# A change to a kernel

A Trainium2 kernel in raw Bass. Each change is traced through the code before it is run; then its result is given, and at the end why.

## The inputs

From the reference program:

~~~python
kernel_name = 'mk_decoder_postln_d1_seqx_r4_9ef18f'
~~~

The reference program's inputs, by name, type and shape:

~~~text
x: float32 [16, 128, 256]
ctx_1024: float32 [16, 128, 256]
L0_attn_wq_lin: float32 [256, 256]
L0_attn_bq_lin: float32 [256]
L0_attn_wk_lin: float32 [256, 256]
L0_attn_bk_lin: float32 [256]
L0_attn_wv_lin: float32 [256, 256]
L0_attn_bv_lin: float32 [256]
L0_attn_wq_loc: float32 [256, 256]
L0_attn_bq_loc: float32 [256]
L0_attn_wk_loc: float32 [256, 256]
L0_attn_bk_loc: float32 [256]
L0_attn_wv_loc: float32 [256, 256]
L0_attn_bv_loc: float32 [256]
L0_attn_wo: float32 [256, 256]
L0_attn_bo: float32 [256]
L0_attn_wg1: float32 [768, 256]
L0_attn_bg1: float32 [256]
L0_attn_wg2: float32 [256, 256]
L0_attn_bg2: float32 [256]
L0_attn_rel_bias: float32 [129, 16]
L0_attn_ln_g: float32 [256]
L0_attn_ln_b: float32 [256]
L0_xattn_Wq: float32 [256, 256]
L0_xattn_Wk: float32 [256, 256]
L0_xattn_Wv: float32 [256, 256]
L0_xattn_Wo: float32 [256, 256]
L0_ffn_router_weight: float32 [32, 256]
L0_ffn_router_bias: float32 [32]
L0_ffn_gate_w: float32 [32, 128, 256]
L0_ffn_up_w: float32 [32, 128, 256]
L0_ffn_down_w: float32 [32, 256, 128]
L0_ffn_shared_gate_w: float32 [256, 256]
L0_ffn_shared_up_w: float32 [256, 256]
L0_ffn_shared_down_w: float32 [256, 256]
~~~

## The kernel

This version passes the check below. Parts that the changes do not touch are left out, as marked.

~~~python
from contextlib import ExitStack
import concourse.bass as bass
import numpy as np
from concourse import mybir
F32 = mybir.dt.float32
F16 = mybir.dt.float16
ALU = mybir.AluOpType
ACT = mybir.ActivationFunctionType
AX_X = mybir.AxisListType.X
U32 = mybir.dt.uint32
P = 128
D = 256
KT = D // P
NB = 16
# ... lines 15 to 20 left out
NE = 32
NGRP = 4
EG = NE // NGRP
TOPK = 4
# ... lines 25 to 30 stand in the diff
BLOCKS = CAP // P
NDEST = NB * P * TOPK
RW = D + 2
# ... lines 34 to 38 left out
TAB_STEPS = 19
# ... lines 40 to 44 left out
C_SG, C_SU, C_SD = 1024, 1280, 1536
# ... lines 46 to 53 left out
W_PIECES = [(0, c * WCHUNK, WCHUNK) for c in (*FIRST_PIECES, *range(NPROJ, W1COLS // WCHUNK))] + [(1, c, 228) for c in range(0, W2COLS, 228)]
# ... lines 55 to 58 left out
def wait(eng, sem, value):
    if not isinstance(value, int) or value > 0:
        eng.wait_ge(sem, value)
def live(n, count=NB):
    return 0 <= n < count
def unrolled(lag, step, count=NB):
# ... lines 65 to 72 stand in the diff
            k = order.index(use) if use in order else 0
            while use in order and i + k // len(order) >= 0:
# ... lines 75 to 81 stand in the diff
    es = ExitStack()
    with es:
        def sb(name, shape, dt=F32, st=es):
            return st.enter_context(nc.sbuf_tensor(name, shape, dt))
        stage_sems = []
        def sem(name):
            stage_sems.append(nc.alloc_semaphore(name=name))
            return stage_sems[-1]
        banks = [es.enter_context(nc.psum_tensor(f"bank{i}", [P, 512], F32)) for i in range(8)]
        xs = sb("xs", [P, NB, D])
# ... lines 92 to 98 left out
        padrow = sb("padrow", [P, RW], U32)
# ... lines 100 to 110 left out
        x_rows = nc.dram_tensor("x_rows", ((NE * BLOCKS + 1) * P, RW), U32, kind="Internal").ap()
# ... lines 112 to 115 left out
        with ExitStack() as st:
# ... lines 117 to 123 left out
            rows = s1("rows", [P, 4 * D])
# ... lines 125 to 179 left out
            LAGS = {"T": 0, "Z2": 8, "P0": 5, "PJ3": 4, "P1": 5, "Z1": 7, "S0": 4, "S1": 4, "P2": 5, "KV0": 5, "KV1": 5, "P3": 5,
                    "TT": 6, "PJ5": 3, "PJ1": 3, "NUM": 5, "WO": 10, "PJ4": 2, "S2": 4, "S3": 4, "PJ2": 3}
            ORDERS = [["PJ3", "S1", "S2"],
# ... lines 183 to 212 left out
            with nc.Block() as block:
                @block.sync
                def _(sp):
                    def piece(c):
                        t, col, width = W_PIECES[c]
# ... lines 218 to 238 left out
                def _(pool):
# ... lines 240 to 248 left out
                    def low_part(c):
                        t, col, width = W_PIECES[c]
# ... lines 251 to 364 left out
                def _(act):
                    def high_part(c):
                        t, col, width = W_PIECES[c]
                        act.wait_ge(w_in[c % WB], 16 * (c // WB + 1))
                        act.activation(w_parts[0][t][:, :, col:col + width], wst[:, c % WB, :, 0:width], ACT.Copy).then_inc(w_hi_done, 1)
                    for c in range(3):
                        t, col, width = W_PIECES[c]
# ... lines 372 to 420 left out
                    def exps(n, g):
                        if live(n):
                            act.wait_ge(sc_part[g], (GH - 1) * (n + 1))
                            act.wait_ge(sc_rd[g], n + 1)
                            for j in range(GH):
                                done = act.activation(sc[:, g, j], sc[:, g, j], ACT.Exp, bias=mn[:, n % 2, g, j:j + 1], scale=-1.0)
# ... lines 427 to 494 left out
                def _(dve):
                    def low_part(c):
                        t, col, width = W_PIECES[c]
# ... lines 498 to 627 left out
                    def x1(n):
# ... lines 629 to 661 left out
                def _(pe):
# ... lines 663 to 665 left out
                    def scores(n, g):
                        if live(n):
# ... lines 668 to 673 left out
                            for m in range(KT):
                                for t, (qq, kk) in enumerate(((q_hi, k_hi), (q_hi, k_lo), (q_lo, k_hi))):
                                    for j in (g, g + 1):
                                        r = slice(32 * j, 32 * j + 32)
                                        done = pe.matmul(sc_bank[j][:, m * 2 * P:(m + 1) * 2 * P], qq[r, s, m],
# ... lines 679 to 759 left out
                    def gate1(n):
                        if live(n):
# ... lines 762 to 766 left out
                            for m in range(KT):
                                t = 0
                                for w, hp in ((w_hi, 0), (w_lo, 0), (w_hi, 1)):
                                    for k in range(6):
                                        part = (lwT_hi, lwT_lo)[hp][:, s, k] if k < 4 else hT[:, n, hp, k - 4]
                                        col = C_WG1 + (k // 2) * D + m * P
# ... lines 773 to 829 left out
        c.sem, c.banks, c.x_rows, c.y_rows = sem, banks, x_rows, y_rows
        c.xs, c.xT, c.w_hi, c.w_lo = xs, hT, w2_hi, w2_lo
        c.ident, c.par, c.neghalf = ident, par, neghalf
        c.tri, c.rbias = sb("tri", [P, P]), sb("rbias", [P, NE])
        c.ones = sb("ones", [P, P])
        c.we_hi, c.we_lo = ([sb(f"{name}{j}", [P, 1 + j // 4, NE * EI], F16) for j in range(5)] for name in ("we_hi", "we_lo"))
        c.first, c.count = sb("first", [P, NE]), sb("count", [P, NE])
# ... lines 837 to 842 stand in the diff
        nc.clear_and_free_semaphores(stage_sems[kept:])
        nc.all_engine_barrier()
        expert_layer(nc, c, consts, out)
class Shared:
    pass
def chain(eng, sem, per, n):
    done = [0]
    def link(instruction):
        done[0] += 1
        instruction.then_inc(sem, 1)
        eng.wait_ge(sem, per * n + done[0])
# ... lines 854 to 857 left out
def cross_attention(nc, c, ctx_t, experts, consts, rbias_d, out):
    sem, banks, xs, w_hi, w_lo, ident, par, neghalf = c.sem, c.banks, c.xs, c.w_hi, c.w_lo, c.ident, c.par, c.neghalf
    ctx_tiles = ctx_t.rearrange("(k p) (b t) -> p k b t", p=P, t=P)
    shared = c
    with ExitStack() as st:
        def s2(name, shape, dt=F32):
            return st.enter_context(nc.sbuf_tensor(name, shape, dt))
# ... lines 865 to 872 stand in the diff
        xk_lo = s2("xk_lo", [P, 2, KT, 2, P], F16)
        xv_hi = s2("xv_hi", [P, 2, NH, HD + 1], F16)
        xv_lo = s2("xv_lo", [P, 2, NH, HD + 1], F16)
# ... lines 876 to 884 left out
        xmv = s2("xmv", [P, 2, 2])
        xvar = s2("xvar", [P, 2, 1])
        xrstd = s2("xrstd", [P, 2, 1])
# ... lines 888 to 907 stand in the diff
            return room[u][:, 0:D].rearrange("p (k t) -> p k t", k=KT)
        def of_heads(u):
            return room[u][:, 0:D].rearrange("p (h d) -> p h d", h=NH)
# ... lines 911 to 914 left out
        rows4 = s2("rows4", [P, RR, TOPK, RW], U32)
# ... lines 916 to 958 left out
        def pair(parts, piece, n):
            return parts[piece][:, :, 2 * n * EI:(2 * n + 2) * EI]
        def arrived(piece):
# ... lines 962 to 967 stand in the diff
                sp.dma_start(shared.tri[:], consts[:, P:2 * P]).then_inc(rc_in, 16)
                sp.dma_start(shared.first[:], consts[:, 2 * P:2 * P + NE]).then_inc(rc_in, 16)
                sp.dma_start(dest_f[:].rearrange("p n k -> p (n k)"), consts[:, 2 * P + 2 * NE + 1:]).then_inc(rc_in, 16)
                sp.dma_start(shared.rbias[:], rbias_d.rearrange("(a n) -> a n", a=1).broadcast_to([P, NE])).then_inc(rc_in, 16)
                def context(n):
                    if live(n):
                        wait(sp, clo_r, n - 1)
                        sp.dma_start(cst[:, n % 2], ctx_tiles[:, :, n]).then_inc(ctx_in[n % 2], 16)
                def expert(n, k):
                    if live(n):
                        wait(sp, we_lo_done[k], len(PIECES[k]) * n)
                        sp.dma_start(east[:, k], experts[:, n, k]).then_inc(we_in[k], 16)
                def spread_rows(n):
                    if live(n):
                        q = n % RR
                        sp.wait_ge(xhl_lo, n + 1)
                        wait(sp, shared.scattered[q], 16 * TOPK * (n // RR))
                        sp.dma_start(rows4[:, q, :, 0:D], xhl[:, n % 4].bitcast(U32).rearrange("p s d -> p (s d)").unsqueeze(1).to_broadcast([P, TOPK, D])
                                     ).then_inc(spread[q], 16)
                for i in range(NB + 7):
                    expert(i - 2, 0)
# ... lines 989 to 994 stand in the diff
                             (grep[:], PAD), (cand[:, :, NE:], PAD), (crep[:], PAD)):
                    pool.memset(t, v).then_inc(ones_set, 1)
                def c_low(n):
                    if live(n):
                        pool.wait_ge(chi_r, n + 1)
                        wait(pool, filled["XPK"], n - 1)
                        wait(pool, filled["XPV"], n - 1)
                        pool.tensor_tensor(c_lo[:, n % 2], cst[:, n % 2], c_hi[:, n % 2], ALU.subtract).then_inc(clo_r, 1)
                def x1_low(n):
                    if live(n):
                        pool.wait_ge(x1hi_r, n + 1)
                        pool.tensor_tensor(x1[:, n % 2, 1], xs[:, n], x1[:, n % 2, 0], ALU.subtract).then_inc(x1lo_r, 1)
# ... lines 1007 to 1012 left out
                def ao_low(n):
                    if live(n):
                        pool.wait_ge(aohi_r, n + 1)
                        pool.tensor_tensor(aox[:, n % 2, 1], ao[:, n % 2], aox[:, n % 2, 0], ALU.subtract).then_inc(aolo_r, 1)
                def pow_(n):
                    if live(n):
# ... lines 1019 to 1021 left out
                        pool.tensor_scalar(xvar[:, s], xmv[:, s, 1:2], LN_EPS, None, ALU.add).then_inc(xln_var, 1)
                        pool.wait_ge(xln_var, n + 1)
                        pool.tensor_tensor(xrstd[:, s], xvar[:, s], neghalf[:], ALU.pow).then_inc(xln_rstd, 1)
                def xhl_low(n):
                    if live(n):
                        pool.wait_ge(xhl_hi, n + 1)
                        pool.tensor_tensor(xhl[:, n % 4, 1], xs[:, n], xhl[:, n % 4, 0], ALU.subtract).then_inc(xhl_lo, 1)
# ... lines 1029 to 1050 left out
            def _(act):
# ... lines 1052 to 1078 left out
                def xq_high(n):
                    if live(n):
                        act.wait_ge(filled["XPQ"], n + 1)
                        wait(act, xsc_ps[NG - 1], n - 1)
                        act.activation(xq_hi[:, n % 2], features("XPQ"), ACT.Copy, scale=-QK_SCALE).then_inc(xqhi_r, 1)
                def xv_high(n):
                    if live(n):
                        act.wait_ge(filled["XPV"], n + 1)
                        wait(act, xpv_ps, NG * (n - 1))
                        act.activation(xv_hi[:, n % 2, :, 0:HD], of_heads("XPV"), ACT.Copy).then_inc(xvhi_r, 1)
                def exps(n, g):
                    if live(n):
                        act.wait_ge(xmn_r[g], n + 1)
                        wait(act, xpT_ps[g], n)
                        for j in range(GH):
                            done = act.activation(scx[:, g, j], sc_bank[g][:, j * P:(j + 1) * P], ACT.Exp, bias=mnx[:, n % 2, g, j:j + 1],
                                                  scale=-1.0)
                        done.then_inc(xsc_exp[g], 1)
                def pT_high(n, g):
                    if live(n):
                        act.wait_ge(xpT_ps[g], n + 1)
                        wait(act, xpv_ps, NG * n + g - 1)
                        act.activation(pTx_hi[:, g % 2], pT_bank[g][:].rearrange("p (h k) -> p h k", h=GH), ACT.Copy).then_inc(xpThi_r[g], 1)
                def ao_high(n):
                    if live(n):
                        act.wait_ge(xpv_rd, n + 1)
                        wait(act, filled["XT2"], n - 1)
                        act.activation(aox[:, n % 2, 0], ao[:, n % 2], ACT.Copy).then_inc(aohi_r, 1)
                def aT_(n):
                    if live(n):
                        act.wait_ge(filled["XT2"], n + 1)
                        wait(act, filled["XWO"], n - 1)
                        act.activation(aT[:, n % 2], flipped("XT2"), ACT.Copy).then_inc(emptied["XT2"], 1)
                def xhl_high(n):
                    if live(n):
# ... lines 1114 to 1116 left out
                        act.activation(xhl[:, n % 4, 0], xs[:, n], ACT.Copy).then_inc(xhl_hi, 1)
                def x2T_(n):
                    if live(n):
                        act.wait_ge(filled["TX"], n + 1)
                        act.activation(shared.xT[:, n], flipped("TX"), ACT.Copy).then_inc(emptied["TX"], 1)
                def logits_exp(n):
                    if live(n):
# ... lines 1124 to 1132 stand in the diff
                    aT_(i - 6)
                    x1_high(i)
                    logits_exp(i - 7)
# ... lines 1136 to 1141 left out
                    pT_high(i - 4, 0)
                    xhl_high(i - 6)
                    pT_high(i - 4, 1)
# ... lines 1145 to 1151 stand in the diff
                dve.wait_ge(ones_set, 7)
                dve.tensor_copy(shared.count[:], shared.first[:]).then_inc(count_set, 1)
                dve.wait_ge(count_set, 1)
# ... lines 1155 to 1159 left out
                def p_low(n, g):
                    if live(n):
                        dve.wait_ge(xpThi_r[g], n + 1)
                        wait(dve, xpv_ps, NG * n + g - 1)
                        dve.tensor_tensor(pTx_lo[:, g % 2], pT_bank[g][:].rearrange("p (h k) -> p h k", h=GH), pTx_hi[:, g % 2],
                                          ALU.subtract).then_inc(xpT_rd[g], 1)
                def xk_low(n):
                    if live(n):
                        wait(dve, xsc_ps[NG - 1], n - 1)
                        dve.wait_ge(xkhi_r, 2 * (n + 1))
                        for b in range(2):
                            dve.scalar_tensor_tensor(xk_lo[:, n % 2, :, b], features("XPK"), par[:, b:b + 1], xk_hi[:, n % 2, :, b],
                                                     ALU.mult, ALU.subtract).then_inc(emptied["XPK"], 1)
                def xq_low(n):
                    if live(n):
                        dve.wait_ge(xqhi_r, n + 1)
                        dve.scalar_tensor_tensor(xq_lo[:, n % 2], features("XPQ"), -QK_SCALE, xq_hi[:, n % 2], ALU.mult, ALU.subtract
                                                 ).then_inc(emptied["XPQ"], 1)
                def xv_low(n):
                    if live(n):
                        dve.wait_ge(xvhi_r, n + 1)
                        dve.tensor_tensor(xv_lo[:, n % 2, :, 0:HD], of_heads("XPV"), xv_hi[:, n % 2, :, 0:HD], ALU.subtract).then_inc(emptied["XPV"], 1)
# ... lines 1182 to 1186 left out
                def ao_(n):
                    if live(n):
                        dve.wait_ge(xpv_rec, n + 1)
                        wait(dve, aolo_r, n - 1)
                        dve.tensor_tensor(ao[:, n % 2].rearrange("p (h d) -> p h d", h=NH), o_heads[:, :, 0:HD],
                                          rsx[:, n % 2].unsqueeze(2).to_broadcast([P, NH, HD]), ALU.mult).then_inc(xpv_rd, 1)
# ... lines 1193 to 1205 left out
                        dve.tensor_scalar(xs[:, n], room["XWO"][:, 0:D], xmv[:, s, 0:1], xrstd[:, s], ALU.subtract, ALU.mult).then_inc(x2_ready, 1)
# ... lines 1207 to 1252 left out
                def places(n):
                    if live(n):
# ... lines 1255 to 1258 left out
                        dve.tensor_tensor(shared.count[:], room["CN"][:, NE:2 * NE], shared.count[:], ALU.add).then_inc(emptied["CN"], 1)
                        link(dve.tensor_tensor(ykey[:, s], slots[:, s], selc[:, s], ALU.mult))
                        dve.wait_ge(emptied["CN"], n + 1)
                def slots_(n):
                    if live(n):
# ... lines 1264 to 1266 left out
                        link(dve.tensor_scalar(slot_ix[:, n], y8[:, s, 0:TOPK], -1.0, None, ALU.add))
                        wait(dve, shared.scattered[z], 16 * TOPK * (n // RR))
                        link(dve.tensor_copy(rows4[:, z, :, D:D + 1], dest_f[:, n].unsqueeze(2)))
                def payload(n):
                    if live(n):
                        s, z = n % 2, n % RR
                        link = chain(dve, pay_step, PAY_STEPS, n)
                        link(dve.tensor_tensor(wpick[:, s], ykey[:, s].unsqueeze(1).to_broadcast([P, TOPK, NE]),
# ... lines 1275 to 1289 stand in the diff
                    slots_(i - 5)
                    mins(i - 1, 2)
                    groups(i - 4)
# ... lines 1293 to 1302 left out
            def _(pe):
# ... lines 1304 to 1306 left out
                W = (w_hi, w_lo)
                C = (c_hi, c_lo)
                def products(u, lhs, rhs, tiles, width, first=True):
                    for m in range(tiles):
                        t = 0
                        for x_, y_ in ((0, 0), (0, 1), (1, 0)):
                            for k in range(KT):
                                last = pe.matmul(room[u][:, m * width:(m + 1) * width], lhs(x_, k, m), rhs(y_, k, m),
                                                 start=first and t == 0, stop=t == 5)
                                t += 1
                    last.then_inc(filled[u], 1)
# ... lines 1318 to 1322 left out
                def x1_T(n):
                    if live(n):
                        wait_turn(pe, "XT", n)
# ... lines 1326 to 1342 left out
                def scores(n, g):
                    if live(n):
# ... lines 1345 to 1349 left out
                        for m in range(KT):
                            for t, (qq, kk) in enumerate(((xq_hi, xk_hi), (xq_hi, xk_lo), (xq_lo, xk_hi))):
                                for j in (g, g + 1):
                                    r = slice(32 * j, 32 * j + 32)
                                    done = pe.matmul(sc_bank[j][:, m * 2 * P:(m + 1) * 2 * P], qq[r, s, m],
# ... lines 1355 to 1376 left out
                def ao_T(n):
                    if live(n):
                        wait_turn(pe, "XT2", n)
                        pe.wait_ge(aolo_r, n + 1)
                        flip("XT2", aox[:, n % 2])
                def out_proj(n):
                    if live(n):
                        wait_turn(pe, "XWO", n)
                        pe.wait_ge(emptied["XT2"], n + 1)
# ... lines 1386 to 1392 left out
                def logits(n):
                    if live(n):
# ... lines 1395 to 1397 left out
                        for x_, y_ in ((0, 0), (0, 1), (1, 0)):
                            for k in range(KT):
                                last = pe.matmul(room["LG"][:, 0:NE], shared.xT[:, n, x_, k], W[y_][:, k, C_RT:C_RT + NE], start=t == 0, stop=t == 5)
                                t += 1
                        last.then_inc(filled["LG"], 1)
                def counts(n):
                    if live(n):
                        wait_turn(pe, "CN", n)
# ... lines 1406 to 1412 stand in the diff
                    ao_T(i - 5)
                    weighted(i - 4, 1)
                    transposed(i - 4, 3)
                    counts(i - 7)
                    logits(i - 6)
                    out_proj(i - 5)
                    scores(i - 3, 2)
                    weighted(i - 4, 2)
# ... lines 1421 to 1437 stand in the diff
    REGS = 16
    L_GT, L_GU, L_SILU, L_HI, L_DN, L_YO = 2, 4, 6, 7, 9, 10
    LAG3 = L_YO
    YS = 4
    with ExitStack() as st:
        def s3(name, shape, dt=F32):
            return st.enter_context(nc.sbuf_tensor(name, shape, dt))
        known = s3("known", [P, 1 + NE])
# ... lines 1446 to 1450 left out
        ntile = s3("ntile", [P, NE])
        cums = s3("cums", [P, 2, PADC + NE])
        after = s3("after", [P, NE])
        taken = s3("taken", [P, NE])
        used = s3("used", [P, 1])
        block = s3("block", [P, 1])
        owner = s3("owner", [P, 1])
# ... lines 1458 to 1473 stand in the diff
            eh_hi = s3t("eh_hi", [P, U, EI], F16)
            eh_lo = s3t("eh_lo", [P, U, EI], F16)
        yg = s3("yg", [P, YS, TOPK * D])
        ypair = s3("ypair", [P, 2, 2 * D])
        yquad = s3("yquad", [P, 2, D])
        ysum = s3("ysum", [P, 4, D])
        fin = s3("fin", [P, 4, D])
        fstats = s3("fstats", [P, 2, 6])
        fmv = s3("fmv", [P, 4, 2])
        fvar = s3("fvar", [P, 2, 1])
# ... lines 1484 to 1493 stand in the diff
        dn_ps, yo_r = sem("dn_ps"), sem("yo_r")
        stored = [sem(f"stored{k}") for k in range(YO)]
        y_in = [sem(f"y_in{k}") for k in range(YS)]
# ... lines 1497 to 1503 stand in the diff
        def xg_word(dt, q, w):
            return xg[:, q, D + w:D + w + 1].bitcast(dt)
        with nc.Block() as block_:
# ... lines 1507 to 1523 stand in the diff
                        sp.wait_ge(tab_ready, 2)
                    if n >= NE and n % REGS == 0:
                        _, rows = nc.values_load_multi_w_load_instructions(
                            tile_row[0:1, n - NE:n - NE + REGS], engines=[mybir.EngineType.SP], min_val=0, max_val=NE * CAP,
                            skip_runtime_bounds_check_because="the table's rows are at most NE * CAP")
                    if n >= G:
                        m = n - G
                        sp.wait_ge(stored[m % YO], 16 * (m // YO + 1))
                    sp.dma_start(xg[:, n % G], c.x_rows[bass.ds(rows[n % REGS] if n >= NE else rows[n], P), :]).then_inc(gathered[n % G], 16)
                for q in range(YO):
                    sp.wait_ge(stored[q], 16 * NT // YO)
                for n in range(NB):
                    wait(sp, pair_r, n - YS + 1)
                    sp.dma_start(yg[:, n % YS], c.y_rows[n * P * TOPK:(n + 1) * P * TOPK, :].rearrange("(p k) d -> p (k d)", k=TOPK)
                                 ).then_inc(y_in[n % YS], 16)
                for p in range(4):
                    sp.wait_ge(sent[p], 16 * NB // 4)
            @block_.gpsimd
            def _(pool):
# ... lines 1543 to 1547 left out
                def final(i, p, h):
                    n = i
                    if live(n):
                        pool.wait_ge(y_in[n % YS], 16 * (n // YS + 1))
                        wait(pool, quad_r, n - 1)
                        pool.tensor_tensor(ypair[:, n % 2], yg[:, n % YS, 0:2 * D], yg[:, n % YS, 2 * D:4 * D], ALU.add).then_inc(pair_r, 1)
                    n = i - 2
                    if live(n):
                        pool.wait_ge(f_var, n + 1)
                        wait(pool, fin_r, n - 1)
                        pool.tensor_tensor(frstd[:, n % 2], fvar[:, n % 2], neghalf[:], ALU.pow).then_inc(f_rstd, 1)
# ... lines 1559 to 1574 stand in the diff
                        act.wait_ge(gt_ps, n + 1)
                        wait(act, gu_ps, n - U + 1)
                        act.activation(gT[:, n % U], GT_BANK[n % len(GT_BANK)], ACT.Copy).then_inc(gt_r, 1)
                    n = i - L_HI
                    if live(n, NT):
                        act.wait_ge(eh_r, n + 1)
                        wait(act, dn_ps, n - U + 1)
                        act.activation(eh_hi[:, n % U], eh[:, n % U], ACT.Copy).then_inc(ehhi_r, 1)
                    n = i - L_SILU
                    if live(n, NT):
                        act.wait_ge(gu_ps, n + 1)
                        wait(act, eh_r, n - U + 1)
                        act.activation(eg[:, n % U], GU_BANK[n % len(GU_BANK)][:, 0:EI], ACT.Silu).then_inc(eg_r, 1)
                unrolled(LAG3, tile, NT)
                for n in range(NB):
                    act.wait_ge(fin_r, n + 1)
# ... lines 1591 to 1597 stand in the diff
                dve.wait_ge(pads, 1)
                link(dve.tensor_scalar(thr[:], known[:, 2:1 + NB], float(P), None, ALU.mult))
                link(dve.tensor_tensor(over[:], cnt[:].unsqueeze(2).to_broadcast([P, NE, NB - 1]),
                                       thr[:].unsqueeze(1).to_broadcast([P, NE, NB - 1]), ALU.is_gt))
                link(dve.tensor_reduce(ntile[:], over[:], AX_X, ALU.add))
# ... lines 1603 to 1611 left out
                link(dve.scalar_tensor_tensor(taken[:], after[:], 1.0, ntile[:], ALU.mult, ALU.mult, accum_out=used[:]))
                link(dve.scalar_tensor_tensor(block[:], owner[:], float(BLOCKS), place, ALU.mult, ALU.add))
                link(dve.tensor_tensor(block[:], block[:], used[:], ALU.subtract))
                link(dve.tensor_scalar(block[:], block[:], 1.0, float(NE * BLOCKS), ALU.add, ALU.min))
                link(dve.tensor_scalar(owner[:], owner[:], float(NE - 1), None, ALU.min))
                link(dve.tensor_scalar(diag[:, 0], ident[:], owner[:], None, ALU.mult))
                link(dve.tensor_scalar(diag[:, 1], ident[:], block[:], None, ALU.mult))
# ... lines 1619 to 1642 stand in the diff
                        dve.wait_ge(dn_ps, n + 1)
                        wait(dve, stored[n % YO], 16 * (n // YO))
                        dve.tensor_scalar(yo[:, n % YO], DN_BANK[n % 2][:, 0:D], xg_word(F32, n % G, 1), None, ALU.mult).then_inc(yo_r, 1)
                    n = i - L_HI
                    if live(n, NT):
                        dve.wait_ge(ehhi_r, n + 1)
                        wait(dve, dn_ps, n - U + 1)
                        dve.tensor_tensor(eh_lo[:, n % U], eh[:, n % U], eh_hi[:, n % U], ALU.subtract).then_inc(ehlo_r, 1)
                    n = i - L_SILU
                    if live(n, NT):
                        dve.wait_ge(eg_r, n + 1)
                        wait(dve, ehlo_r, n - U + 1)
                        dve.tensor_tensor(eh[:, n % U], GU_BANK[n % len(GU_BANK)][:, EI:2 * EI], eg[:, n % U], ALU.mult).then_inc(eh_r, 1)
                unrolled(LAG3, tile, NT)
                def final(i, p, h):
                    n = i
                    if live(n):
                        dve.wait_ge(pair_r, n + 1)
                        wait(dve, ysum_r, n - 1)
                        dve.tensor_tensor(yquad[:, n % 2], ypair[:, n % 2, 0:D], ypair[:, n % 2, D:2 * D], ALU.add).then_inc(quad_r, 1)
                        dve.wait_ge(quad_r, n + 1)
                        wait(dve, fin_r, n - 3)
                        dve.tensor_tensor(ysum[:, n % 4], yquad[:, n % 2], xs[:, n], ALU.add).then_inc(ysum_r, 1)
# ... lines 1666 to 1672 left out
                        dve.tensor_scalar(fvar[:, p], fmv[:, n % 4, 1:2], LN_EPS, None, ALU.add).then_inc(f_var, 1)
# ... lines 1674 to 1681 left out
            def _(pe):
                def products(o, lhs, rhs, tiles, width):
                    for m in range(tiles):
                        t = 0
                        for x_, y_ in ((0, 0), (0, 1), (1, 0)):
                            for k in range(KT):
                                done = pe.matmul(o[:, m * width:(m + 1) * width], lhs(x_, k, m), rhs(y_, k, m),
# ... lines 1689 to 1713 stand in the diff
                    if live(n, NT):
                        if n == NE:
                            pe.wait_ge(tab_ready, 2)
                        if n >= NE and n % REGS == 0:
                            _, values = nc.values_load_multi_w_load_instructions(
                                tile_e[0:1, n - NE:n - NE + REGS], engines=[mybir.EngineType.PE], min_val=0, max_val=(NE - 1) * EI,
                                skip_runtime_bounds_check_because="the table's values are at most (NE - 1) * EI")
                            owners.extend(values)
                        e = owners[n]
                        pe.wait_ge(gt_r, n + 1)
                        wait(pe, eh_r, n - len(GU_BANK) + 1)
                        products(GU_BANK[n % len(GU_BANK)], lambda s_, k, m: E[s_][m * KT + k][:, 0, bass.ds(e, EI)], lambda s_, k, m: gT[:, n % U, s_, k], 2, P).then_inc(gu_ps, 1)
                    n = i
                    if live(n, NT):
                        pe.wait_ge(gathered[n % G], 16 * (n // G + 1))
                        wait(pe, gt_r, n - len(GT_BANK) + 1)
                        for part in range(2):
                            for k in range(KT):
                                done = pe.transpose(GT_BANK[n % len(GT_BANK)][:, part, k], xg[:].bitcast(F16)[:, n % G, (part * KT + k) * P:(part * KT + k + 1) * P],
                                                    c.ident16[:])
                        done.then_inc(gt_ps, 1)
                    n = i - L_DN
                    if live(n, NT):
                        e = owners[n]
                        H = (eh_hi, eh_lo)
                        pe.wait_ge(ehlo_r, n + 1)
                        wait(pe, yo_r, n - 1)
                        for t, (x_, y_) in enumerate(((0, 0), (0, 1), (1, 0))):
                            done = pe.matmul(DN_BANK[n % 2][:, 0:D].rearrange("p (h w) -> p h w", h=2), H[x_][:, n % U], E[y_][4][:, :, bass.ds(e, EI)],
                                             start=t == 0, stop=t == 2)
                        done.then_inc(dn_ps, 1)
                unrolled(LAG3, tile, NT)
def kernel(**inp):
# ... lines 1747 to 1772 left out
    eye, earlier = np.eye(P, dtype=np.float32), (place[:, None] < place[None]).astype(np.float32)
# ... lines 1774 to 1784 left out
~~~

## The check

Each version is built for the chip and then run in the instruction-level simulator with its race detector on. The run must end, and the outputs must be finite and agree with the reference within bounds. A version can fail by a data race, a semaphore race, a deadlock, NaN or inf, wrong values, a read of memory that it has not written, or a refusal by the build. The simulator fills memory that was never written with NaN and refuses most reads of bytes that still belong to an earlier tile. The race detector takes semaphore waits and drains, with what follows from them, as order. Queue order serves between TensorE's matmuls and transposes, except in the row-tile case below; on another engine it does not order a compute instruction's write after an earlier compute instruction's read, whatever the distance. It also counts as data races, when nothing orders them, two engines on one PSUM bank and 32-partition quadrant, reads included; two matmuls from different row tiles of one tiling mode into one bank and quadrant; and two Pool instructions in which different Q7 cores both read or both write the same 16 partitions, the cores being counted from each operand's start partition. A wait on an engine's compute instruction covers its earlier compute instructions. Most reads of SBUF or PSUM bytes last written under another tensor's name are refused, padding included.

## Change 1, to the kernel above

~~~diff
--- before.py
+++ after.py
@@ -25,6 +25,8 @@
 EI = 128
 EW = 6 * EI
 PIECES = ((0, 1, 2), (3, 4))
+NCH = NB // 2
+FIRST_SH = 17
 ROUTE_SCALE = 2.5
 NT = NB * TOPK + NE
 CAP = NB * P + P
@@ -65,8 +67,8 @@
     for i in range(count + lag):
         step(i, i % 2, i // 2)
 class Turns:
-    def __init__(self, orders, lags, reads, emptied):
-        self.orders, self.lags, self.reads, self.emptied = orders, lags, reads, emptied
+    def __init__(self, orders, lags, reads, emptied, counts={}):
+        self.orders, self.lags, self.reads, self.emptied, self.counts = orders, lags, reads, emptied, counts
     def wait(self, pe, use, n):
         i = n + self.lags[use]
         for order in self.orders:
@@ -75,7 +77,7 @@
                 k -= 1
                 prev = order[k % len(order)]
                 tile = i + k // len(order) - self.lags[prev]
-                if 0 <= tile < NB:
+                if 0 <= tile < self.counts.get(prev, NB):
                     pe.wait_ge(self.emptied[prev], self.reads.get(prev, 1) * (tile + 1))
                     break
 def decoder_kernel(nc, x, ctx_t, wcat, vecs, rowvecs, rel_bias, consts, masks, experts, rbias_d, out):
@@ -837,6 +839,7 @@
         c.ident16 = sb("ident16", [P, P], F16)
         c.padrow, c.padded = padrow, padded
         c.scattered = [sem(f"scattered{k}") for k in range(RR)]
+        c.fill_row, c.fill_r, c.filled = sb("fill_row", [P, NE], U32), sem("fill_r"), sem("filled")
         kept = len(stage_sems)
         cross_attention(nc, c, ctx_t, experts, consts, rbias_d, out)
         nc.all_engine_barrier()
@@ -865,8 +868,12 @@
         cst = s2("cst", [P, 2, KT, P])
         c_hi = s2("c_hi", [P, 2, KT, P], F16)
         c_lo = s2("c_lo", [P, 2, KT, P], F16)
-        x1 = s2("x1", [P, 2, 2, D], F16)
-        x1T = s2("x1T", [P, 2, 2, KT, P], F16)
+        with ExitStack() as to_queries:
+            x1 = to_queries.enter_context(nc.sbuf_tensor("x1", [P, 2, 2, D], F16))
+            x1T = to_queries.enter_context(nc.sbuf_tensor("x1T", [P, 2, 2, KT, P], F16))
+        shid = s2("shid", [P, 2, KT, P])
+        sh_hi = s2("sh_hi", [P, 2, KT, P], F16)
+        sh_lo = s2("sh_lo", [P, 2, KT, P], F16)
         xq_hi = s2("xq_hi", [P, 2, KT, P], F16)
         xq_lo = s2("xq_lo", [P, 2, KT, P], F16)
         xk_hi = s2("xk_hi", [P, 2, KT, 2, P], F16)
@@ -888,20 +895,23 @@
         o_bank, shared_banks = banks[4], banks[0:4] + banks[5:8]
         o_heads = o_bank[:, 0:NH * (HD + 1)].rearrange("p (h d) -> p h d", h=NH)
         LAGS = {"TX": 6, "XPV": 3, "S0": 3, "S1": 3, "XT2": 5, "P3": 4, "CN": 7, "LG": 6, "XWO": 5, "S2": 3, "S3": 3, "P1": 3,
-                "XT": 0, "P0": 3, "XPK": 2, "P2": 3, "XPQ": 1}
+                "XT": 0, "P0": 3, "XPK": 2, "P2": 3, "XPQ": 1, "GU0": FIRST_SH, "GU1": FIRST_SH, "SD": FIRST_SH + 1}
         ORDERS = [["TX", "CN", "P0"],
                   ["S2", "P2"],
                   ["XPV", "LG", "S3"],
                   ["P3", "P1"],
-                  ["S1", "XT"],
-                  ["XT2", "XWO", "XPQ"],
-                  ["S0", "XPK"]]
+                  ["S1", "XT", "GU0"],
+                  ["XT2", "XWO", "XPQ", "GU1"],
+                  ["S0", "XPK", "SD"]]
         room = {u: shared_banks[[u in order for order in ORDERS].index(True)] for u in LAGS}
         sc_bank, pT_bank = [room[f"S{g}"] for g in range(NG)], [room[f"P{g}"] for g in range(NG)]
         x2_ready = sem("x2_ready")
         filled = {u: sem(f"xps_{u}") for u in LAGS}
         emptied = {u: x2_ready if u == "XWO" else sem(f"xrd_{u}") for u in LAGS}
-        wait_turn = Turns(ORDERS, LAGS, {"XPK": 2}, emptied).wait
+        wait_turn = Turns(ORDERS, LAGS, {"XPK": 2, "GU0": 2, "GU1": 2}, emptied, {"GU0": NCH, "GU1": NCH, "SD": NCH}).wait
+        shhi_r, shlo_r = sem("shhi_r"), sem("shlo_r")
+        def gate_up(b, j):
+            return room[f"GU{b}"][:, j * D:(j + 1) * D].rearrange("p (k t) -> p k t", k=KT)
         def flipped(u):
             return room[u][:].bitcast(F16)[:, 0:2 * D].rearrange("p (s k t) -> p s k t", s=2, k=KT)
         def features(u):
@@ -962,6 +972,13 @@
             k = int(piece >= len(PIECES[0]))
             at = 2 * EI * (piece - k * len(PIECES[0]))
             return east[:, k, at:at + 2 * EI * (1 + piece // 4)].rearrange("p (h w) -> p h w", w=2 * EI)
+        def pad_rows(eng, kind, part):
+            eng.wait_ge(shared.fill_r, 1)
+            _, rows = nc.values_load_multi_w_load_instructions(
+                shared.fill_row[0:1, part * NE // 2:(part + 1) * NE // 2], engines=[kind], min_val=0, max_val=NE * CAP - P,
+                skip_runtime_bounds_check_because="an expert's rows start at a multiple of CAP and are at most CAP - P")
+            for v in rows:
+                eng.dma_start(shared.x_rows[bass.ds(v, P), :], shared.padrow[:]).then_inc(shared.filled, 16)
         with nc.Block() as block:
             @block.sync
             def _(sp):
@@ -989,6 +1006,7 @@
                     spread_rows(i - 7)
                     expert(i - 4, 1)
                     context(i)
+                pad_rows(sp, mybir.EngineType.SP, 0)
             @block.gpsimd
             def _(pool):
                 for t, v in ((xv_hi[:, :, :, HD:HD + 1], 1.0), (xv_lo[:, :, :, HD:HD + 1], 0.0), (shared.ones[:], 1.0), (gsum[:, :, NGRP:], PAD),
@@ -1124,9 +1142,21 @@
                         act.wait_ge(filled["LG"], n + 1)
                         wait(act, score_step, SCORE_STEPS * (n - 2) + 1)
                         act.activation(rt_e[:, n % 2], room["LG"][:, 0:NE], ACT.Exp, scale=-1.0).then_inc(emptied["LG"], 1)
-                for i in range(NB + 7):
+                def sh_gate(n, b):
+                    if live(n, NCH):
+                        act.wait_ge(filled[f"GU{b}"], n + 1)
+                        wait(act, shlo_r, n)
+                        act.activation(shid[:, b], gate_up(b, 0), ACT.Silu).then_inc(emptied[f"GU{b}"], 1)
+                def sh_high(n):
+                    if live(n, NCH):
+                        act.wait_ge(emptied["GU0"], 2 * (n + 1))
+                        act.wait_ge(emptied["GU1"], 2 * (n + 1))
+                        wait(act, filled["SD"], n)
+                        act.activation(sh_hi[:], shid[:], ACT.Copy).then_inc(shhi_r, 1)
+                for i in range(NB + 11):
                     ao_high(i - 6)
                     pT_high(i - 5, 2)
+                    sh_high(i - FIRST_SH - 2)
                     xv_high(i - 4)
                     we_high(i - 4, 0)
                     x2T_(i - 7)
@@ -1145,7 +1175,10 @@
                     xk_high(i - 3)
                     exps(i - 4, 3)
                     x1T_(i - 1)
+                    sh_gate(i - FIRST_SH - 1, 0)
                     xq_high(i - 2)
+                    sh_gate(i - FIRST_SH - 1, 1)
+                pad_rows(act, mybir.EngineType.Activation, 1)
             @block.vector
             def _(dve):
                 dve.wait_ge(rc_in, 64)
@@ -1275,15 +1308,35 @@
                                                y8[:, s, 0:TOPK].unsqueeze(2).to_broadcast([P, TOPK, NE]), ALU.is_equal))
                         link(dve.tensor_tensor(wpick[:, s], wpick[:, s], wt[:, s].unsqueeze(1).to_broadcast([P, TOPK, NE]), ALU.mult))
                         link(dve.tensor_reduce(rows4[:, z].bitcast(F32)[:, :, D + 1], wpick[:, s], AX_X, ALU.add))
-                for i in range(NB + 5):
+                def sh_mult(n, b):
+                    if live(n, NCH):
+                        dve.wait_ge(emptied[f"GU{b}"], 2 * n + 1)
+                        dve.tensor_tensor(shid[:, b], gate_up(b, 1), shid[:, b], ALU.mult).then_inc(emptied[f"GU{b}"], 1)
+                def sh_low(n):
+                    if live(n, NCH):
+                        dve.wait_ge(shhi_r, n + 1)
+                        wait(dve, filled["SD"], n)
+                        dve.tensor_tensor(sh_lo[:], shid[:], sh_hi[:], ALU.subtract).then_inc(shlo_r, 1)
+                def sh_add(n):
+                    if live(n, NCH):
+                        dve.wait_ge(filled["SD"], n + 1)
+                        dve.tensor_tensor(xs[:, 2 * n:2 * n + 2], room["SD"][:].rearrange("p (b d) -> p b d", b=2), xs[:, 2 * n:2 * n + 2], ALU.add
+                                          ).then_inc(emptied["SD"], 1)
+                for i in range(NB + 9):
                     chosen(i - 5)
+                    sh_mult(i - FIRST_SH + 1, 0)
                     xq_low(i)
                     p_low(i - 2, 2)
+                    sh_mult(i - FIRST_SH + 1, 1)
                     xv_low(i - 1)
+                    sh_add(i - FIRST_SH)
                     mins(i - 1, 1)
                     weights(i - 5)
                     places(i - 5)
+                    if i == NB + 4:
+                        dve.tensor_scalar(shared.fill_row[:], shared.count[:], -1.0, None, ALU.add).then_inc(shared.fill_r, 1)
                     mins(i - 1, 0)
+                    sh_low(i - FIRST_SH + 1)
                     scores_(i - 4)
                     st(i - 3)
                     p_low(i - 2, 3)
@@ -1406,7 +1459,25 @@
                         pe.wait_ge(mask_step, MASK_STEPS * (n + 1))
                         pe.matmul(room["CN"][:, 0:NE], shared.tri[:], selc[:, n % 2], start=True, stop=True)
                         pe.matmul(room["CN"][:, NE:2 * NE], shared.ones[:], selc[:, n % 2], start=True, stop=True).then_inc(filled["CN"], 1)
-                for i in range(NB + 7):
+                def sh_in(n, b):
+                    if live(n, NCH):
+                        wait_turn(pe, f"GU{b}", n)
+                        for j, col in enumerate((C_SG, C_SU)):
+                            for m in range(KT):
+                                t = 0
+                                for x_, y_ in ((0, 0), (1, 0), (0, 1)):
+                                    for k in range(KT):
+                                        done = pe.matmul(gate_up(b, j)[:, m], W[x_][:, k, col + m * P:col + (m + 1) * P], shared.xT[:, 2 * n + b, y_, k],
+                                                         start=t == 0, stop=t == 5)
+                                        t += 1
+                        done.then_inc(filled[f"GU{b}"], 1)
+                def sh_out(n):
+                    if live(n, NCH):
+                        H = (sh_hi, sh_lo)
+                        wait_turn(pe, "SD", n)
+                        pe.wait_ge(shlo_r, n + 1)
+                        products("SD", lambda s, k, m: H[s][:, m, k], lambda s, k, m: W[s][:, k, C_SD:C_SD + D], 2, D)
+                for i in range(NB + 10):
                     x2_T(i - 6)
                     v_proj(i - 3)
                     scores(i - 3, 0)
@@ -1421,17 +1492,17 @@
                     weighted(i - 4, 3)
                     transposed(i - 3, 1)
                     x1_T(i)
+                    sh_in(i - FIRST_SH, 0)
                     transposed(i - 3, 0)
                     k_proj(i - 2)
+                    sh_out(i - FIRST_SH - 1)
                     transposed(i - 3, 2)
                     q_proj(i - 1)
+                    sh_in(i - FIRST_SH, 1)
                     weighted(i - 3, 0)
 def expert_layer(nc, c, consts, out):
     sem, banks, xs, W, ident, neghalf = c.sem, c.banks, c.xs, (c.w_hi, c.w_lo), c.ident, c.neghalf
     E = (c.we_hi, c.we_lo)
-    CT = 2
-    NCH = NB // CT
-    CW = CT * P
     U = 6
     G = 20
     YO = 8
@@ -1458,16 +1529,11 @@
         diag = s3("diag", [P, 2, P])
         tile_e = s3("tile_e", [P, P], U32)
         tile_row = s3("tile_row", [P, P], U32)
-        fill_row = s3("fill_row", [P, NE], U32)
         with ExitStack() as before_tail:
             def s3t(name, shape, dt=F32):
                 return before_tail.enter_context(nc.sbuf_tensor(name, shape, dt))
             xg = s3t("xg", [P, G, RW], U32)
             yo = s3t("yo", [P, YO, D])
-            sgate = s3t("sgate", [P, 2, KT, CW])
-            shid = s3t("shid", [P, 2, KT, CW])
-            sh_hi = s3t("sh_hi", [P, 2, KT, CW], F16)
-            sh_lo = s3t("sh_lo", [P, 2, KT, CW], F16)
             gT = s3t("gT", [P, U, 2, KT, P], F16)
             eg = s3t("eg", [P, U, EI])
             eh = s3t("eh", [P, U, EI])
@@ -1484,10 +1550,7 @@
         frstd = s3("frstd", [P, 2, 1])
         k_in = sem("k_in")
         pads = sem("pads")
-        fill_r, filled = sem("fill_r"), sem("filled")
         tab_step, tab_ps, tab_ready = sem("tab_step"), sem("tab_ps"), sem("tab_ready")
-        sg_ps, su_ps, sd_ps = sem("sg_ps"), sem("su_ps"), sem("sd_ps")
-        sg_r, shid_r, shhi_r, shlo_r, sacc_r = sem("sg_r"), sem("shid_r"), sem("shhi_r"), sem("shlo_r"), sem("sacc_r")
         gathered = [sem(f"gathered{k}") for k in range(G)]
         gt_ps, gt_r = sem("gt_ps"), sem("gt_r")
         gu_ps, eg_r, eh_r, ehhi_r, ehlo_r = sem("gu_ps"), sem("eg_r"), sem("eh_r"), sem("ehhi_r"), sem("ehlo_r")
@@ -1497,7 +1560,6 @@
         pair_r, quad_r, ysum_r = sem("pair_r"), sem("quad_r"), sem("ysum_r")
         f_stat, f_mv, f_var, f_rstd, fin_r = sem("f_stat"), sem("f_mv"), sem("f_var"), sem("f_rstd"), sem("fin_r")
         sent = [sem(f"sent{k}") for k in range(4)]
-        G_BANK, U_BANK, D_BANK = banks[0:2], banks[2:4], banks[4:6]
         TAB_BANK = banks[5]
         GT_BANK = [b[:].bitcast(F16)[:, 0:2 * D].rearrange("p (s k t) -> p s k t", s=2, k=KT) for b in banks[5:8]]
         GU_BANK, DN_BANK = banks[0:3], banks[3:5]
@@ -1507,17 +1569,10 @@
             @block_.sync
             def _(sp):
                 sp.dma_start(known[:], consts[:, 2 * P + NE:2 * P + 2 * NE + 1]).then_inc(k_in, 16)
-                sp.wait_ge(fill_r, 1)
-                for half_ in range(2):
-                    _, rows = nc.values_load_multi_w_load_instructions(
-                        fill_row[0:1, half_ * NE // 2:(half_ + 1) * NE // 2], engines=[mybir.EngineType.SP], min_val=0, max_val=NE * CAP - P,
-                        skip_runtime_bounds_check_because="an expert's rows start at a multiple of CAP and are at most CAP - P")
-                    for v in rows:
-                        sp.dma_start(c.x_rows[bass.ds(v, P), :], c.padrow[:]).then_inc(filled, 16)
                 for q in range(RR):
                     sp.wait_ge(c.scattered[q], 16 * TOPK * len(range(q, NB, RR)))
                 sp.wait_ge(c.padded, 16)
-                sp.wait_ge(filled, 16 * NE)
+                sp.wait_ge(c.filled, 16 * NE)
                 rows = [e * CAP for e in range(NE)]
                 for n in range(NT):
                     if n == NE:
@@ -1559,16 +1614,6 @@
                 unrolled(2, final)
             @block_.scalar
             def _(act):
-                def shared_chunk(i, p, h):
-                    n = i
-                    if live(n, NCH):
-                        act.wait_ge(sg_ps, n + 1)
-                        wait(act, shid_r, n - 1)
-                        act.activation(sgate[:, p], G_BANK[p][:].rearrange("p (m t) -> p m t", m=KT), ACT.Silu).then_inc(sg_r, 1)
-                        act.wait_ge(shid_r, n + 1)
-                        wait(act, sd_ps, n - 1)
-                        act.activation(sh_hi[:, p], shid[:, p], ACT.Copy).then_inc(shhi_r, 1)
-                unrolled(0, shared_chunk, NCH)
                 def tile(i, s, h):
                     n = i - L_GT
                     if live(n, NT):
@@ -1591,7 +1636,6 @@
                     act.dma_start(out[n], fin[:, n % 4]).then_inc(sent[n % 4], 16)
             @block_.vector
             def _(dve):
-                dve.tensor_scalar(fill_row[:], c.count[:], -1.0, None, ALU.add).then_inc(fill_r, 1)
                 link = chain(dve, tab_step, TAB_STEPS, 0)
                 link(dve.tensor_tensor(cnt[:], c.count[:], c.first[:], ALU.subtract))
                 dve.wait_ge(k_in, 16)
@@ -1619,24 +1663,6 @@
                 dve.wait_ge(tab_ps, 1)
                 dve.tensor_scalar(tile_row[:], TAB_BANK[:, P:2 * P], float(P), None, ALU.mult).then_inc(tab_ready, 1)
                 dve.tensor_scalar(tile_e[:], TAB_BANK[:, 0:P], float(EI), None, ALU.mult).then_inc(tab_ready, 1)
-                def shared_chunk(i, p, h):
-                    n = i
-                    if live(n, NCH):
-                        dve.wait_ge(sg_r, n + 1)
-                        dve.wait_ge(su_ps, n + 1)
-                        wait(dve, shlo_r, n - 1)
-                        dve.tensor_tensor(shid[:, p], U_BANK[p][:].rearrange("p (m t) -> p m t", m=KT), sgate[:, p], ALU.mult
-                                          ).then_inc(shid_r, 1)
-                        dve.wait_ge(shhi_r, n + 1)
-                        wait(dve, sd_ps, n - 1)
-                        dve.tensor_tensor(sh_lo[:, p], shid[:, p], sh_hi[:, p], ALU.subtract).then_inc(shlo_r, 1)
-                    n, q = i - 1, 1 - p
-                    if live(n, NCH):
-                        dve.wait_ge(sd_ps, n + 1)
-                        some = slice(n * CT, n * CT + CT)
-                        dve.tensor_tensor(xs[:, some], D_BANK[q][:].rearrange("p (a d) -> p a d", a=CT), xs[:, some], ALU.add
-                                          ).then_inc(sacc_r, 1)
-                unrolled(1, shared_chunk, NCH)
                 def tile(i, s, h):
                     n = i - L_YO
                     if live(n, NT):
@@ -1689,25 +1715,8 @@
                                                  start=t == 0, stop=t == 5)
                                 t += 1
                     return done
-                def shared_chunk(i, p, h):
-                    n = i
-                    if live(n, NCH):
-                        for col, bank, done in ((C_SG, G_BANK[p], sg_ps), (C_SU, U_BANK[p], su_ps)):
-                            wait(pe, shid_r, n - 1)
-                            products(bank, lambda s, k, m: W[s][:, k, col + m * P:col + (m + 1) * P],
-                                     lambda s, k, m: c.xT[:, n * CT:(n + 1) * CT, s, k], KT, CW).then_inc(done, 1)
-                    n, q = i - 1, 1 - p
-                    if live(n, NCH):
-                        H = (sh_hi, sh_lo)
-                        pe.wait_ge(shlo_r, n + 1)
-                        wait(pe, sacc_r, n - 1)
-                        products(D_BANK[q], lambda s, k, m: H[s][:, q, k, m * P:(m + 1) * P],
-                                 lambda s, k, m: W[s][:, k, C_SD:C_SD + D], CT, D).then_inc(sd_ps, 1)
-                    if i == 0:
-                        pe.wait_ge(tab_step, TAB_STEPS)
-                        pe.matmul(TAB_BANK[:, 0:2 * P], c.ones[:], diag[:].rearrange("p s t -> p (s t)"), start=True, stop=True).then_inc(tab_ps, 1)
-                unrolled(1, shared_chunk, NCH)
-                pe.wait_ge(sacc_r, NCH)
+                pe.wait_ge(tab_step, TAB_STEPS)
+                pe.matmul(TAB_BANK[:, 0:2 * P], c.ones[:], diag[:].rearrange("p s t -> p (s t)"), start=True, stop=True).then_inc(tab_ps, 1)
                 owners = [e * EI for e in range(NE)]
                 def tile(i, s, h):
                     n = i - L_GU
~~~

### Trace

1. Hunks in order.
- Constants `NCH = 8` and `FIRST_SH = 17`; `Turns` gains `counts`.
- `fill_row`, `fill_r` and `filled` move to the shared object, before `kept`.
- `x1`/`x1T` sit in an inner stack closed at once; `shid`, `sh_hi`, `sh_lo` follow it.
- `LAGS`/`ORDERS` gain GU0 (bank of S1, XT), GU1 (bank of XT2, XWO, XPQ) and SD (bank of S0, XPK).
- `pad_rows` is issued by SP and ACT at the ends of their streams.
- `sh_gate`, `sh_high` are on ACT; `sh_mult`, `sh_low`, `sh_add` and the `fill_row` write are on DVE; `sh_in`, `sh_out` are on PE; loop counts grow.
- `expert_layer` loses `shared_chunk` on ACT, DVE and PE, its buffers, semaphores and banks, the fill DMAs, and `pe.wait_ge(sacc_r, NCH)`.

2. Loop bounds.
- PE runs i to 25: `sh_in(7)` at 24, `sh_out(7)` at 25.
- ACT runs to 26: `sh_gate(7)` at 25, `sh_high(7)` at 26.
- DVE runs to 24: `sh_mult(7)` and `sh_low(7)` at 23, `sh_add(7)` at 24.
All eight chunks are covered.

3. Does the reused memory race? `x1` and `x1T` are 2048 B each per partition; `shid` is 2048 B, `sh_hi` and `sh_lo` 1024 B each. `sh_gate(0,0)` waits on `filled["GU0"]`, a PE instruction of trip 17. PE did `x1_T(15)` in trip 15 and `q_proj(15)` in trip 16, and a wait on PE covers its earlier instructions. `sh_high` and `sh_low` come behind that. Each piece is written under its new name before it is read, so the overlay is ordered.

4. Bank turns.
- GU0, n=0, i=17: XT tile 17 is dead, S1 tile 14 is awaited. At i=18, S1(15) looks back to GU0 tile 0 and waits for 2. GU0 n=2 at i=19 finds XT and S1 dead and waits for GU0(1), value 4.
- GU1 n=0 waits for XWO(12); ao_T(13) at i=18 waits for GU1(0).
- SD n=0 at i=18 waits for S0(15); n=1 waits for SD(0).
The two increments per tile, ACT then DVE, are ordered by `dve.wait_ge(emptied[...], 2 * n + 1)`, so no value can be met by a different increment.

5. Deadlock? DVE trip 16 runs `sh_mult(0,0)`, `p_low(14,2)`, `sh_mult(0,1)`, then `sh_low(0)`. `sh_low(0)` needs `sh_high(0)`, third in ACT trip 19 behind `ao_high(13)` and `pT_high(14,2)`.
`ao_high(13)` needs `ao_(13)`, whose call is hidden. PE trip 18 puts `ao_T(13)` before `scores(15, 2)`, which `mins(15, 2)` in DVE trip 16 needs. The printed DVE calls up to that one are contiguous and hold no `ao_`, so `ao_(13)` is done by trip 15.
Could ACT trip 18 hold an `exps(15, g)` that needs a later `mins`? Tile 15's scores need `xk_high(15)`, which follows the hidden ACT lines in trip 18, so `exps(15, ·)` must be in trip 19, after `sh_high(0)`.
`sh_in(0,1)` needs `x2_ready` at 13. Since `xq_low(15)` in DVE trip 15 already depends on value 12, the hidden normalisation of tile 11 is done by trip 14 and that of tile 12 by trip 15. No cycle appears.

6. New arithmetic. `sh_in` sums W hi·x hi, W lo·x hi and W hi·x lo over k, six matmuls with start at t=0 and stop at t=5, one group after another in the bank. `sh_out` writes tile m to columns 256m, and `sh_add` reads them as tile 2n+b. xT of tiles 14 and 15 was already used by `logits` at PE trip 21, before `sh_in(7)`. The values match the removed code. The add to `xs` follows PE's SD, which is behind the transposes of those tiles' x2.

7. WAR on `shid`, `sh_hi`, `sh_lo`: `wait(act, shlo_r, n)` lies behind both readers of `shid`; `wait(act, filled["SD"], n)` and its DVE twin lie behind the matmuls. Ordered.

8. Fill rows. At DVE trip 20 `places(15)` ends with a wait on `emptied["CN"]` of 16, so `count` is final before `fill_row` is computed. Slices 0:16 and 16:32 each go to one queue, and the only wait on `filled` is for the full 512. The semaphores precede `kept`, so the clear spares them. Pad rows start where an expert's tokens end. The space and semaphore totals cannot be formed from the printed lines.

9. What did the removed `pe.wait_ge(sacc_r, NCH)` guard? `TAB_BANK = banks[5]`, and `GT_BANK` is built from `banks[5:8]`, so `GT_BANK[0]` is bank 5 as well. DVE, after `dve.wait_ge(tab_ps, 1)`, reads `TAB_BANK[:, P:2 * P]` into `tile_row` and `TAB_BANK[:, 0:P]` into `tile_e`. Formerly DVE did these reads before its shared chunks, so PE's wait on `sacc_r` covered them before the tile loop.

10. PE now issues the TAB matmul and goes to `tile(0)`. At n=0 the GU and DN parts are dead. The transpose part does `pe.wait_ge(gathered[0], 16)`, then `wait(pe, gt_r, n - len(GT_BANK) + 1)` with value -2, which emits nothing. It then transposes into `GT_BANK[0]`: 512 fp16 elements, 1024 B, the same bytes as TAB columns 0 to 255.

11. Does `gathered[0]` imply the DVE reads? SP waits for `scattered`, `padded` and `c.filled`, and reaches `sp.wait_ge(tab_ready, 2)` only at `n == NE`, which is 32. The gather for tile 0 uses the static row 0. No term depends on `tab_ready` or on a DVE instruction after `tab_ps`. PE's own `tab_ready` wait also comes at n = 32. Nothing orders DVE's reads of bank 5 with PE's transposes into it. The Trainium skill's PSUM page says that a TensorE write and a VectorE read on one bank and quadrant at once collide and are not arbitrated, so a semaphore is needed.

12. The other removed waits: banks 0 to 4 have their last users before the barrier, so GU and DN start clean. `xs` is finished before the barrier for the final sum.

13. Weighing: the fused shared expert holds together in order and value. The one fault is the lost order on bank 5 between the table reads and the first tile's transposes. It is missing on every schedule, so the race detector should report it. The forecast is a data race.

Verdict before the run: it fails with a data race (chance of passing: 6 in 100).

### Result

The version failed with a data race.

~~~text
PsumBankConflict: PSUM bank conflict (core 0): DVE READ(bank5) and the earlier PE WRITE(bank5) both use PSUM bank 5, partitions 0-31, and nothing orders them: the earlier instruction is PE instruction #6037 and engine DVE is only synchronized with PE instructions through #6033.
Prior Instruction I-18599 :  PE Matmult out=[dt.float16@bank5_set+384:[[1024, 128], [1, 128]]] in=[dt.float16@ident16_set:[[128, 128], [1, 128]], dt.float16@xg_set+384:[[10320, 128], [1, 128]]] start_tensor_calc=True stop_tensor_calc=True is_transpose=True tile_size=(128, 128) tile_position=(0, 0)  update:S[gt_ps]++1
Current Instruction I-17487 : DVE TensorScalarPtr wait:S[tab_ps]>=1 out=[dt.uint32@tile_row_set:[[128, 128], [1, 128]]] in=[dt.float32@bank5_set+128:[[512, 128], [1, 128]], 128] op0=AluOpType.mult reverse0=False op1=AluOpType.bypass reverse1=False apply_transpose=False is_tensor_scalar_addr=False is_scalar_tensor_tensor=False is_tensor_tensor_scan=False negate_second_output=False  update:S[tab_ready]++1
~~~

## Trying a fix

Steps 9 to 11 found it. PE #6037 is tile 0's fourth transpose, at `bank5_set+384`; DVE's `tile_row` read is ordered only through #6033, four earlier, the `TAB_BANK` matmul. PE must wait for both `tab_ready` increments before its tile loop.

~~~diff
--- before.py
+++ after.py
@@ -1718,4 +1718,5 @@
                 pe.wait_ge(tab_step, TAB_STEPS)
                 pe.matmul(TAB_BANK[:, 0:2 * P], c.ones[:], diag[:].rearrange("p s t -> p (s t)"), start=True, stop=True).then_inc(tab_ps, 1)
+                pe.wait_ge(tab_ready, 2)
                 owners = [e * EI for e in range(NE)]
                 def tile(i, s, h):
~~~

The second `tab_ready` increment comes with DVE's last read of `TAB_BANK`, so every transpose into bank 5 now follows both reads. DVE needs only `tab_ps` from PE there, which the matmul ahead of the wait supplies, so no cycle arises. No buffer or semaphore is added, and the later wait at `n == NE` stays true. The remaining risk is a fault further on, in the tile loop or the values, that the first one hid. Chance of passing: 90 in 100.

The patched version passed the check.

The run confirms the cause: one added wait, which puts both table reads ahead of tile 0's transposes, passes with the rest of the change untouched; the patched version was not run on a chip. The patch cures the fault. It holds back no work that could rightly start earlier: PE's first tile instruction behind the waits is a transpose into bank 5. Directly ahead of the transposes at `n == 0`, behind the `gathered` wait, the same wait would also serve.

## Why change 1 failed

When a bank is used first under one name and then, in the same quadrants, under another, DVE's last read under the first must be ordered before PE's first write under the second, directly or through other waits. The removed `pe.wait_ge(sacc_r, NCH)` gave that order, and so did the removed `pe.wait_ge(shlo_r, n + 1)` in PE's shared chunks, since DVE makes its `shlo_r` increments after the table reads. A run on a chip could go wrong, depending on timing: by the Trainium skill's PSUM page, overlapping accesses raise an error and mostly give the reader wrong data; transposes that land first overwrite the table (not run).

The trace in hindsight. The forecast before the first run was right. Steps 9 to 11 decided it, and they hold: the list of removed waits led to the lost order on bank 5. Step 5 infers the places of `ao_` and of the normalisation from left-out lines, and step 8 could not form the space and semaphore totals; the failing version was built and ran to the expert layer, and the patched version keeps the fused code unchanged and passes, so both doubts are settled for the simulator.

To carry over. When a block is moved out of a phase, list every wait that goes with it, and for each PSUM bank and quadrant used on both sides of that block check what still orders one engine's last access before it ahead of another engine's first access after it.
